# A change to a kernel

A Trainium2 kernel in raw Bass. Each change is traced through the code before it is run; then its result is given, and at the end why.

## The inputs

The reference program's inputs, by name, type and shape:

~~~text
x: float32 [128, 32, 256]
ctx_1024: float32 [128, 257, 256]
mask_1x1xSxS2_bk0: bool [1, 1, 32, 257]
L0_xattn_Wq: float32 [256, 256]
L0_xattn_bq: float32 [256]
L0_xattn_Wk: float32 [256, 256]
L0_xattn_bk: float32 [256]
L0_xattn_Wv: float32 [256, 256]
L0_xattn_bv: float32 [256]
L0_xattn_Wo: float32 [256, 256]
L0_xattn_bo: float32 [256]
L0_attn_W_in: float32 [256, 1024]
L0_attn_b_in: float32 [1024]
L0_attn_conv_w: float32 [512, 1, 4]
L0_attn_conv_b: float32 [512]
L0_attn_A: float32 [512, 16]
L0_attn_C: float32 [512, 16]
L0_attn_Dp: float32 [512]
L0_attn_W_out: float32 [512, 256]
L0_attn_b_out: float32 [256]
L0_ffn_gate_w: float32 [16, 256]
L0_ffn_e_bias: float32 [16]
L0_ffn_gate_proj: float32 [16, 128, 256]
L0_ffn_up_proj: float32 [16, 128, 256]
L0_ffn_down_proj: float32 [16, 256, 128]
L0_ffn_shared_gate_w: float32 [128, 256]
L0_ffn_shared_up_w: float32 [128, 256]
L0_ffn_shared_down_w: float32 [256, 128]
~~~

## The kernel

This version passes the check below. Parts that the changes do not touch are left out, as marked.

~~~python
import concourse.bass as bass
from concourse import mybir
from concourse.alu_op_type import AluOpType as ALU
from contextlib import ExitStack
F32 = mybir.dt.float32
F32R = mybir.dt.float32r
ACT = mybir.ActivationFunctionType
AX = mybir.AxisListType.X
P = 128
BATCH, SEQ, DM = 128, 32, 256
KEYS = 257
HEADS, DK = 16, 16
TOK = BATCH * SEQ
NT = TOK // P
CH = DM // P
BLK = 512
NB = TOK // BLK
TPB = BLK // P
BPB = BLK // SEQ
EI = 512
ECH = EI // P
NS = 16
# ... lines 23 to 29 left out
PAIRS = BATCH // 2
PK = 2 * KEYS
WIN = 258
K_UNITS = tuple((lo, cols, o) for lo, cols in ((0, WIN), (WIN, PK - WIN)) for o in range(CH))
def wait(eng, sem, count):
    if isinstance(count, int) and count <= 0:
        return
    eng.wait_ge(sem, count)
# ... lines 38 to 56 left out
class Mem:
    def __init__(self, nc, ctx, tag):
        self.nc, self.ctx, self.tag = nc, ctx, tag
    def sb(self, name, shape, dt=F32):
        return self.ctx.enter_context(self.nc.sbuf_tensor(f"{self.tag}_{name}", shape, dt))
    def ps(self, name, shape=(P, 512)):
        return self.ctx.enter_context(self.nc.psum_tensor(f"{self.tag}_{name}", list(shape), F32))
# ... lines 64 to 77 left out
class NormStage:
    def __init__(self, nc, m, c, xn, tp, xTh, xTl):
        self.nc, self.c, self.xn, self.tp, self.xTh, self.xTl = nc, c, xn, tp, xTh, xTl
        self.xn_ready, self.tp_ready = m.sem("xn_ready"), m.sem("tp_ready")
        self.hi_ready, self.lo_ready = m.sem("hi_ready"), m.sem("lo_ready")
    def normalise(self, dve, n):
        c = self.c
        wait(dve, self.tp_ready, n)
        for t in range(TPB):
            ti = n * TPB + t
            last = self.nc.vector.tensor_scalar(
                self.xn[:, t * DM:(t + 1) * DM], c["x_tok"][:, bass.ds(ti, 1), :].rearrange("p a d -> p (a d)"),
                c["mv"][:, bass.ds(ti, 1), 0], c["rstd"][:, bass.ds(ti, 1)], ALU.subtract, ALU.mult)
        last.then_inc(self.xn_ready, 1)
    def transposes(self, pe, n):
        pe.wait_ge(self.xn_ready, n + 1)
        wait(pe, self.hi_ready, n * CH)
        wait(pe, self.lo_ready, n * CH)
        for ci in range(CH):
            for t in range(TPB):
                last = self.nc.tensor.transpose(self.tp[ci][:, t * P:(t + 1) * P],
                                                self.xn[:, t * DM + ci * P:t * DM + (ci + 1) * P],
                                                self.c["ident"][:, :])
        last.then_inc(self.tp_ready, 1)
    def high(self, act, n):
        for ci in range(CH):
            act.wait_ge(self.tp_ready, n + 1)
            self.nc.scalar.activation(self.xTh[:, ci, bass.ds(n * BLK, BLK)], self.tp[ci][:, :], ACT.Copy
                                      ).then_inc(self.hi_ready, 1)
    def low(self, dve, n):
        for ci in range(CH):
            cols = bass.ds(n * BLK, BLK)
            dve.wait_ge(self.hi_ready, n * CH + ci + 1)
            self.nc.vector.tensor_tensor(self.xTl[:, ci, cols], self.tp[ci][:, :],
                                         self.xTh[:, ci, cols].bitcast(F32), ALU.subtract
                                         ).then_inc(self.lo_ready, 1)
    def ready(self, pe, n):
        pe.wait_ge(self.lo_ready, (n + 1) * CH)
def set_up(nc, a, c):
    with ExitStack() as ctx:
# ... lines 118 to 137 left out
        def _(act):
# ... lines 139 to 145 left out
            for i in range(3):
                act.wait_ge(w_in[i], 16)
                nc.scalar.activation(c["wh"][:, i, :, :], w_raw[:, i, :, :], ACT.Copy).then_inc(w_high, 1)
# ... lines 149 to 173 left out
        def _(dve):
# ... lines 175 to 194 left out
            for i in range(4):
                dve.wait_ge(x_in[i], 16)
                for t in range(i * XT, (i + 1) * XT):
                    nc.vector.bn_stats(stats[:, t, :], c["x_tok"][:, t, :]).then_inc(stat, 1)
# ... lines 199 to 203 left out
def queries(nc, a, c, xTh, xTl):
    with ExitStack() as ctx:
# ... lines 206 to 209 left out
        norm = NormStage(nc, m, c, m.sb("xn", [P, TPB * DM]), [m.ps(f"tp{i}") for i in range(CH)], xTh, xTl)
# ... lines 211 to 216 left out
        S = {k: m.sem(k) for k in ("last_in", "ctx_in", "v_blk_ready", "last_hi_ready", "last_lo_ready", "v_ready",
                                   "wp_ready", "vw_ready", "vw_out0", "vw_out1", "b_wide_ready", "b_o_ready")}
        q_ready, biased_q, biased = m.sem("q_ready"), m.sem("biased_q"), m.sem("biased")
        block = ctx.enter_context(nc.Block())
        @block.tensor
        def _(pe):
# ... lines 223 to 234 left out
            def block_of_queries(n):
                norm.ready(pe, n)
                cols = bass.ds(n * BLK, BLK)
# ... lines 238 to 262 left out
        def _(act):
            def block_of_queries(n):
                for o in range(CH):
                    act.wait_ge(q_ready, n * CH + o + 1)
                    nc.scalar.activation(c["q"][:, o, bass.ds(n * BLK, BLK)], qp[o][:, :], ACT.Identity,
                                         bias=c["b_qk"][:, 0, o:o + 1]).then_inc(biased_q, 1)
# ... lines 269 to 284 left out
        def _(sp):
            sp.dma_start(last_raw[:, :, :], a["ctx_lastT"]).then_inc(S["last_in"], 16)
            for i in range(2):
                sp.dma_start(c["ctx_raw"][i][:, :, :], a["ctxT"][:, :, i * PK:(i + 1) * PK]).then_inc(S["ctx_in"], 16)
            sp.wait_ge(S["ctx_in"], 32)
            for i in range(NB):
                sp.wait_ge(S["vw_ready"], i + 1)
# ... lines 292 to 295 left out
            for i in range(2):
                sp.wait_ge(S[f"vw_out{i}"], NB // 2 * 64)
        @block.vector
        def _(dve):
# ... lines 300 to 319 left out
            nc.vector.tensor_tensor(c["b_o"][:, :], vp[:, DM:], c["b_o"][:, :], ALU.add).then_inc(S["b_o_ready"], 1)
# ... lines 321 to 328 left out
        def _(pool):
            pool.wait_ge(S["b_o_ready"], 1)
            with pool.Fori(0, NB) as n:
                pool.wait_ge(norm.xn_ready, n + 1)
                xb = c["x_tok"][:, bass.ds(n * TPB, TPB), :]
                nc.gpsimd.tensor_tensor(xb, xb, c["b_o"][:, :].unsqueeze(1).to_broadcast([P, TPB, DM]), ALU.add
                                        ).then_inc(biased, 1)
            pool.wait_ge(biased, NB)
def attention(nc, a, c):
    with ExitStack() as ctx:
# ... lines 339 to 362 left out
        S = {s: m.sem(s) for s in (
            "ctx_in0", "ctx_in1", "ctx_hi_ready", "ctx_lo_ready", "vw_in", "p_zero", "p_last_ready", "p_blk_ready",
            "q_ready", "kp_ready", "k0_ready", "k123_ready", "vp_ready", "v0_ready", "v1_ready", "s_ready", "masked", "exp_ready", "inv_ready",
            "norm_ready", "t_ready", "t_last_ready", "pT0_ready", "pT1_ready",
            "av_ready", "oT_ready", "y_ready", "x_ready", "dve_chain")}
        block = ctx.enter_context(nc.Block())
        turn = [None]
        def arrived(eng, n, par):
            wait(eng, S[f"ctx_in{par}"], (n // 2 if isinstance(n, int) else turn[0] + 2 - par) * 16)
        def load(sp, n, par):
            wait(sp, S["ctx_lo_ready"], n - 1)
            sp.dma_start(ctx_raw[par][:, :, :], a["ctxT"][:, :, bass.ds(n * PK, PK)]
                         ).then_inc(S[f"ctx_in{par}"], 16)
        def load_vw(sp, t):
            wait(sp, S["y_ready"], t)
# ... lines 378 to 422 left out
        def pe_scores(pe, n, b):
# ... lines 424 to 429 left out
            for i in range(4):
                if b == 1:
                    pe.wait_ge(S["masked"], n * 8 + i + 1)
                rows = slice(32 * i, 32 * i + 32)
                for o in range(CH):
                    q = q_now[b][rows, o, :, :].rearrange("p e q -> p (e q)")
                    last = nc.tensor.matmul(sc[i][64 * o:64 * o + 64, 0:KEYS], q,
                                            k[rows, o, b * KEYS:(b + 1) * KEYS], start=True, stop=True,
                                            tile_position=(32 * i, 64 * o))
# ... lines 439 to 452 left out
        def pe_av(pe, n, par, b):
# ... lines 454 to 457 left out
            for g in range(CH):
                for kt in range(2):
                    for j in range(4):
                        hd = slice(g * P + 32 * j, g * P + 32 * j + 32)
                        q0 = j * P + g * 64
                        last = nc.tensor.matmul(ob[b][32 * j:32 * j + 32, g * 64:(g + 1) * 64], v_sb[par][:, b, kt, hd],
                                                pT[b][:, kt, q0:q0 + 64], start=kt == 0, stop=kt == 1,
                                                tile_position=(0, 32 * j))
# ... lines 466 to 475 left out
        def pe_step(pe, n, par):
            first, final = isinstance(n, int) and n == 0, isinstance(n, int) and n == PAIRS - 1
# ... lines 478 to 506 left out
        def act_k(act, n, us):
            for u in us:
                lo, cols, o = K_UNITS[u]
                act.wait_ge(S["kp_ready"], n * 4 + u + 1)
                wait(act, S["s_ready"], n * 8)
                nc.scalar.activation(k[:, o, lo:lo + cols], pj[u % 2][:, 0:cols], ACT.Identity,
                                     bias=c["b_qk"][:, 1, o:o + 1]).then_inc(S["k123_ready"], 1)
# ... lines 514 to 525 left out
        def act_pT(act, n, b):
            act.wait_ge(S["t_ready"], n * 4 + b * 2 + 1)
            wait(act, S["av_ready"], n * 2 + b - 1)
            nc.scalar.activation(pT[b][:, 0, :], sc[2 * b][:, :], ACT.Copy).then_inc(S["pT0_ready"], 1)
# ... lines 530 to 554 left out
        def pool_norm(pool, n, b):
            pool.wait_ge(S["inv_ready"], n * 2 + b + 1)
            nc.gpsimd.tensor_tensor(prob[:, b, :, :], prob[:, b, :, :],
                                    inv[b][:, :].unsqueeze(2).to_broadcast([P, 4, KEYS]), ALU.mult
                                    ).then_inc(S["norm_ready"], 1)
        def pool_q(pool, n, b):
            wait(pool, S["s_ready"], n * 8 - 4 + b * 4)
            q = c["q"][:, :, bass.ds((n * 2 + b) * SEQ, SEQ)]
            nc.gpsimd.tensor_tensor(q_now[b][:, :, :, :], q.unsqueeze(2).to_broadcast([P, CH, 2, SEQ]),
                                    c["odd_even"][:, :].unsqueeze(1).unsqueeze(3).to_broadcast([P, CH, 2, SEQ]),
                                    ALU.mult).then_inc(S["q_ready"], 1)
        def pool_step(pool, n, par, more=True):
# ... lines 567 to 574 left out
        def _(pool):
# ... lines 576 to 581 left out
            with pool.Fori(0, PAIRS // 2 - 2) as j:
# ... lines 583 to 586 left out
        def dve_k(dve, n):
            lo, cols, o = K_UNITS[0]
            dve.wait_ge(S["kp_ready"], n * 4 + 1)
            wait(dve, S["s_ready"], n * 8)
            nc.vector.tensor_scalar(k[:, o, lo:lo + cols], pj[0][:, 0:cols], c["b_qk"][:, 1, o:o + 1], None, ALU.add
# ... lines 592 to 617 left out
        def dve_p_last(dve, n):
            dve.wait_ge(S["norm_ready"], n * 2 + 2)
            wait(dve, S["t_last_ready"], n)
            nc.vector.tensor_tensor(p_last[:, :, :],
                                    prob[:, :, :, KEYS - 1].rearrange("p b g -> p (b g)").unsqueeze(1).to_broadcast([P, 4, 8]),
                                    c["quarter"][:, :].unsqueeze(2).to_broadcast([P, 4, 8]), ALU.mult
                                    ).then_inc(S["p_last_ready"], 1)
        def dve_p_blk(dve, n, par):
            dve.wait_ge(S["t_last_ready"], n + 1)
            if par == 0:
                dve.wait_ge(S["p_zero"], 1)
                wait(dve, S["y_ready"], n // 2 if isinstance(n, int) else turn[0] + 1)
            rows = slice(32 * par, 32 * par + 32)
            nc.vector.tensor_tensor(p_blk[rows, 64 * par:64 * par + 64].rearrange("p (b q) -> p b q", b=2),
                                    last_ps[rows, :].unsqueeze(1).to_broadcast([32, 2, SEQ]),
                                    c["batch_rows"][rows, :].unsqueeze(2).to_broadcast([32, 2, SEQ]), ALU.mult
                                    ).then_inc(S["p_blk_ready"], 1)
        def dve_o(dve, ch, n, par, b):
            dve.wait_ge(S["av_ready"], n * 2 + b + 1)
            o = ob[b][:, 0:P].rearrange("p (g e q) -> p g e q", g=CH, e=2)
            ch.link(nc.vector.tensor_scalar(o_even[b][:, :, :], o[:, :, 0, :], c["odd_even"][:, 0:1], None, ALU.mult))
            if b == 0 and par == 0:
                wait(dve, S["y_ready"], n // 2 if isinstance(n, int) else turn[0] + 1)
            q0 = (par * 2 + b) * SEQ
            nc.vector.scalar_tensor_tensor(out=oT[:, :, q0:q0 + SEQ], in0=o[:, :, 1, :], scalar=c["odd_even"][:, 1:2],
                                           in1=o_even[b][:, :, :], op0=ALU.mult, op1=ALU.add
                                           ).then_inc(S["oT_ready"], 1)
        def dve_x(dve, t):
            dve.wait_ge(S["y_ready"], t + 1)
            xt = c["x_tok"][:, bass.ds(t, 1), :].rearrange("p a d -> p (a d)")
            nc.vector.tensor_tensor(xt, yb, xt, ALU.add).then_inc(S["x_ready"], 1)
        def dve_stats(dve, ch, t, part):
            if part == 0:
                dve.wait_ge(S["x_ready"], t + 1)
                settle(nc, spot[0:1, 8:9])
                xt = c["x_tok"][:, bass.ds(t, 1), :].rearrange("p a d -> p (a d)")
                ch.add(nc.vector.bn_stats(stats[:, :], xt))
            elif part == 1:
# ... lines 656 to 658 left out
            else:
                ch.sync()
                ch.add(nc.vector.tensor_reduce(c["mv"][:, bass.ds(t, 1), :].rearrange("p a d -> p (a d)"),
                                               mv_tile[:, :].unsqueeze(2), AX, ALU.add))
        def dve_step(dve, ch, n, par, k_next=True):
            first = isinstance(n, int) and n == 0
            tile = None if first or par == 1 else n // 2 - 1 if isinstance(n, int) else turn[0]
            before = None if isinstance(n, int) and n < 3 or par == 0 else (n - 3) // 2 if isinstance(n, int) else turn[0]
            dve_v(dve, n, par, 0)
            dve_mask_max(dve, n, 0)
            if not first:
# ... lines 670 to 678 left out
            if before is not None:
                for part in range(3):
                    dve_stats(dve, ch, before, part)
# ... lines 682 to 687 left out
        def _(dve):
# ... lines 689 to 692 left out
            first = ch.n
            with dve.Fori(0, PAIRS // 2 - 2) as j:
                per = 4 + 3
                ch.at(j * per + first)
                turn[0] = j
                dve_step(dve, ch, j * 2 + 2, 0)
                dve_step(dve, ch, j * 2 + 3, 1)
                assert ch.n == per
            ch.at(first + per * (PAIRS // 2 - 2))
            dve_step(dve, ch, PAIRS - 2, 0)
            dve_step(dve, ch, PAIRS - 1, 1, False)
            for b in range(2):
                dve_o(dve, ch, PAIRS - 1, 1, b)
            dve_p_blk(dve, PAIRS - 1, 1)
            dve_x(dve, NT - 1)
            for part in range(3):
                dve_stats(dve, ch, NT - 1, part)
            ch.sync()
HALF = 2
HB = NB // HALF
HTOK = TOK // HALF
HBATCH = BATCH // HALF
WG, WD = 2 * CH * P, DM
def recurrent(nc, a, c, xTh, xTl):
    with ExitStack() as ctx:
# ... lines 718 to 736 stand in the diff
        HY = BLK // 2
        rstd_dve, rstd_act = inverse_deviation(nc, m, c)
# ... lines 739 to 751 stand in the diff
        @block.tensor
        def _(pe):
            def product(bank, e, cols):
                for ci in range(CH):
                    last = split_matmul(nc, bank[:, :], (c["wih"][:, ci, e * P:(e + 1) * P],
                                                         c["wil"][:, ci, e * P:(e + 1) * P]),
                                        (xTh[:, ci, cols], xTl[:, ci, cols]), ci == 0, ci == CH - 1)
                return last
            def inputs(g, before=None, more=True):
                norm.ready(pe, g)
                for j in range(ECH):
                    wait(pe, S["x_part"], g * ECH + j - 1)
                    product(proj[j % 2], j, bass.ds(g * BLK, BLK)).then_inc(S["proj_ready"], 1)
                    if j == 1 and more:
                        norm.transposes(pe, g + 1)
                    if j == 2 and before is not None:
                        state_inputs(before)
            def state_inputs(g):
# ... lines 770 to 791 stand in the diff
                    wait(pe, S["x_ready"], g * TPB + t - 1)
                    for j in range(ECH):
# ... lines 794 to 819 stand in the diff
        def _(act):
            cv = c["cols"]
            def inputs(g, before=None, steps=None, more=True):
                cols = bass.ds(g * BLK, BLK)
                for j in range(ECH):
                    act.wait_ge(S["proj_ready"], g * ECH + j + 1)
                    wait(act, S["conv_ready"], g * ECH + j - 1)
                    nc.scalar.activation(xpad[j % 2][:, :, TAPS - 1:TAPS - 1 + SEQ],
                                         proj[j % 2][:, :].rearrange("p (b s) -> p b s", s=SEQ), ACT.Identity,
                                         bias=cv[:, j:j + 1]).then_inc(S["x_part"], 1)
                    if steps is not None:
                        recur(0, steps, j * 2)
                    act.wait_ge(S["x_part"], g * ECH + j + 1)
                    nc.scalar.activation(conv[:, j, cols].rearrange("p (b s) -> p b s", s=SEQ), xpad[j % 2][:, :, 0:SEQ],
                                         ACT.Identity, bias=cv[:, 8 + j:9 + j],
                                         scale=cv[:, 12 + j * TAPS:13 + j * TAPS]).then_inc(S["conv_start"], 1)
# ... lines 836 to 866 stand in the diff
                    nc.scalar.activation(proj[j % 2][:, :], proj[j % 2][:, :], ACT.Sigmoid,
                                         bias=cv[:, ECH + j:ECH + j + 1]).then_inc(S["sig_ready"], 1)
                    if steps is not None:
                        recur(1, steps, j * 2)
                        recur(1, steps, j * 2 + 1)
            def gated_block(g, part):
                act.wait_ge(S["gated"], g * ECH + ECH)
                wait(act, S["op_ready"], (g - 1) * TPB + part * 2 + 2)
                nc.scalar.activation(y[:, :, part * HY:(part + 1) * HY], conv[:, :, bass.ds(g * BLK + part * HY, HY)],
                                     ACT.Copy).then_inc(S["y_ready"], 1)
            rstd_act(act)
            for i in range(CH):
# ... lines 879 to 926 stand in the diff
            cv = c["cols"]
            def convolution(g, turned=True, normalised=True):
                for j in range(ECH):
                    if j == 2 and turned:
                        norm.low(dve, g + 1)
                        if normalised:
                            norm.normalise(dve, g + 2)
                    dve.wait_ge(S["conv_start"], g * ECH + j + 1)
                    acc = conv[:, j, bass.ds(g * BLK, BLK)].rearrange("p (b s) -> p b s", s=SEQ)
                    for i in range(1, TAPS):
                        if i > 1:
                            dve.wait_ge(S["conv_step"], (g * ECH + j) * (TAPS - 2) + i - 1)
                        ins = nc.vector.scalar_tensor_tensor(
                            out=acc, in0=xpad[j % 2][:, :, i:i + SEQ],
                            scalar=cv[:, 12 + j * TAPS + i:13 + j * TAPS + i], in1=acc, op0=ALU.mult, op1=ALU.add)
                        ins.then_inc(S["conv_ready"] if i == TAPS - 1 else S["conv_step"], 1)
# ... lines 943 to 949 stand in the diff
                    dve.wait_ge(S["sig_ready"], g * ECH + j + 1)
                    dve.wait_ge(S["dir_ready"], g * ECH + j + 1)
                    nc.vector.tensor_tensor(part, proj[j % 2][:, :], part, ALU.mult).then_inc(S["gated"], 1)
            def outputs(g, ts):
# ... lines 954 to 961 stand in the diff
                    settle(nc, spot[0:1, (t % 2) * 2:(t % 2) * 2 + 1])
                    nc.vector.bn_stats(stats[:, :], xt).then_inc(S["stat_step"], 1)
                    dve.wait_ge(S["stat_step"], ti * 3 + 1)
                    settle(nc, spot[0:1, (t % 2) * 2 + 1:(t % 2) * 2 + 2])
                    nc.vector.bn_aggr(mv_tile[:, :], stats[:, :]).then_inc(S["stat_step"], 1)
                    dve.wait_ge(S["stat_step"], ti * 3 + 2)
                    nc.vector.tensor_copy(c["mv"][:, bass.ds(ti, 1), :].rearrange("p a d -> p (a d)"), mv_tile[:, :]
                                          ).then_inc(S["stat_step"], 1)
            rstd_dve(dve)
            norm.normalise(dve, 0)
            for i in range(CH):
# ... lines 973 to 979 stand in the diff
                convolution(g)
            convolution(NB - 2, True, False)
            convolution(NB - 1, False)
            gated(0, (0, 1, 2, 3))
            with dve.Fori(1, NB) as g:
                for js in ((0, 1), (2, 3)):
                    gated(g, js)
                    outputs(g - 1, js)
            outputs(NB - 1, (0, 1, 2, 3))
            dve.wait_ge(S["stat_step"], NT * 3)
def routing(nc, a, c, xTh, xTl):
    with ExitStack() as ctx:
        m = Mem(nc, ctx, "rt")
        gw_raw = m.sb("gw_raw", [P, CH, P])
        gwh, gwl = m.sb("gwh", [P, CH, P], F32R), m.sb("gwl", [P, CH, P], F32R)
        e_bias = m.sb("e_bias", [P, NE])
        logT = m.sb("logT", [NE, TOK])
        score, choice = m.sb("score", [P, NT, NE]), m.sb("choice", [P, NT, NE])
        beats = [m.sb(f"beats{i}", [P, NT, NE]) for i in range(3)]
# ... lines 999 to 1001 left out
        norm = [m.sb(f"norm{i}", [P, NT]) for i in range(2)]
        weight = c["weight"][:, :, :]
        rstd_dve, rstd_act = inverse_deviation(nc, m, c)
        norm_block = NormStage(nc, m, c, m.sb("xn", [P, TPB * DM]), [m.ps(f"tp{i}") for i in range(CH)], xTh, xTl)
        lg = [m.ps(f"lg{i}") for i in range(2)]
        tk = m.ps("tk")
        w_raw = m.sb("w_raw", [P, WG + WD])
        w_hi, w_lo = m.sb("w_hi", [P, WG + WD], F32R), m.sb("w_lo", [P, WG + WD], F32R)
        act_g, up_sb = ([m.sb(f"{k}{i}", [P, BLK]) for i in range(2)] for k in ("act_g", "up_sb"))
        h = m.sb("h", [P, BLK])
        h_hi, h_lo = m.sb("h_hi", [P, BLK], F32R), m.sb("h_lo", [P, BLK], F32R)
        y_sb = m.sb("y_sb", [P, TPB * DM])
        gp, up, yp = [lg[0], m.ps("gp1")], [lg[1], m.ps("up1")], norm_block.tp
        S = {k: m.sem(k) for k in ("gw_in", "bias_in", "zeroed", "gw_ready", "lg_ready", "logT_ready", "tk_ready",
                                   "score_ready", "chain", "w_in", "w_ready", "g_ready", "u_ready", "act_ready", "up_ready",
                                   "h_ready", "h_hi_ready", "h_lo_ready", "y_ready", "y_read", "x_ready", "next_in")}
        block = ctx.enter_context(nc.Block())
        @block.sync
        def _(sp):
            sp.wait_ge(S["zeroed"], 1)
            sp.dma_start(gw_raw[:, :, 0:NE], a["gate_wT"].rearrange("(c p) n -> p c n", p=P)).then_inc(S["gw_in"], 16)
            sp.dma_start(e_bias[:, :], a["e_bias"]).then_inc(S["bias_in"], 16)
            sp.dma_start(w_raw[:, :], a["w_exp"][0]).then_inc(S["w_in"], 16)
            for e in range(2):
                sp.dma_start(c["w_raw"][e][:, :], a["w_exp"][e + 1]).then_inc(S["next_in"], 16)
            sp.wait_ge(S["next_in"], 32)
        LATE = NB - 4
        def add(pool, b):
            pool.wait_ge(S["y_read"], b + 1)
            xb = c["x_tok"][:, b * TPB:(b + 1) * TPB, :].rearrange("p t d -> p (t d)")
            pool.tensor_tensor(xb, xb, y_sb[:, :], ALU.add).then_inc(S["x_ready"], 1)
        @block.gpsimd
        def _(pool):
# ... lines 1035 to 1042 left out
            for b in range(NB):
                pool.wait_ge(S["act_ready"], b + 1)
                pool.wait_ge(S["up_ready"], b + 1)
                wait(pool, S["h_lo_ready"], b)
                pool.tensor_tensor(h[:, :], act_g[b % 2][:, :], up_sb[b % 2][:, :], ALU.mult).then_inc(S["h_ready"], 1)
# ... lines 1048 to 1055 left out
        def _(pe):
            norm_block.transposes(pe, 0)
            pe.wait_ge(S["gw_ready"], 2)
            for n in range(NB):
# ... lines 1060 to 1063 left out
                for ci in range(CH):
                    cols = slice(n * BLK, (n + 1) * BLK)
                    last = split_matmul(nc, lg[n % 2][:, :], (gwh[:, ci, :], gwl[:, ci, :]),
                                        (xTh[:, ci, cols], xTl[:, ci, cols]), ci == 0, ci == CH - 1)
# ... lines 1068 to 1073 left out
            def down(b):
# ... lines 1075 to 1078 left out
                for t in range(TPB):
                    hs = slice(t * P, (t + 1) * P)
                    last = split_matmul(nc, yp[t // 2][:, t % 2 * DM:(t % 2 + 1) * DM], (h_hi[:, hs], h_lo[:, hs]),
# ... lines 1082 to 1084 left out
            def gate_and_up(b):
                cols = slice(b * BLK, (b + 1) * BLK)
                for kind, bank, done, read in ((0, gp, "g_ready", "act_ready"), (1, up, "u_ready", "up_ready")):
                    wait(pe, S[read], b - 1)
                    for ci in range(CH):
                        w0 = (kind * CH + ci) * P
                        last = split_matmul(nc, bank[b % 2][:, :], (w_hi[:, w0:w0 + P], w_lo[:, w0:w0 + P]),
                                            (xTh[:, ci, cols], xTl[:, ci, cols]), ci == 0, ci == CH - 1)
# ... lines 1093 to 1100 left out
        def _(act):
            rstd_act(act)
            norm_block.high(act, 0)
            for n in range(NB):
# ... lines 1105 to 1107 left out
                nc.scalar.activation(logT[:, n * BLK:(n + 1) * BLK], lg[n % 2][0:NE, :], ACT.Copy
# ... lines 1109 to 1112 left out
            def read_out(b):
                act.wait_ge(S["y_ready"], b + 1)
                wait(act, S["x_ready"], b)
                for i in range(2):
                    last = nc.scalar.activation(y_sb[:, i * BLK:(i + 1) * BLK], yp[i][:, :], ACT.Copy)
                last.then_inc(S["y_read"], 1)
            def gate_and_up(b):
                wait(act, S["h_ready"], b - 1)
                act.wait_ge(S["g_ready"], b + 1)
                nc.scalar.activation(act_g[b % 2][:, :], gp[b % 2][:, :], ACT.Silu).then_inc(S["act_ready"], 1)
                act.wait_ge(S["u_ready"], b + 1)
                nc.scalar.activation(up_sb[b % 2][:, :], up[b % 2][:, :], ACT.Copy).then_inc(S["up_ready"], 1)
            gate_and_up(0)
            for b in range(NB):
                if b + 1 < NB:
                    gate_and_up(b + 1)
                act.wait_ge(S["h_ready"], b + 1)
                wait(act, S["y_ready"], b)
                nc.scalar.activation(h_hi[:, :], h[:, :], ACT.Copy).then_inc(S["h_hi_ready"], 1)
# ... lines 1132 to 1134 left out
        def _(dve):
# ... lines 1136 to 1201 left out
            for b in range(LATE, NB):
                dve.wait_ge(S["y_ready"], b + 1)
                for i in range(2):
                    xb = c["x_tok"][:, b * TPB + 2 * i:b * TPB + 2 * i + 2, :].rearrange("p t d -> p (t d)")
# ... lines 1206 to 1208 left out
def experts(nc, a, c, xTh, xTl, out):
    with ExitStack() as ctx:
# ... lines 1211 to 1219 left out
        up = [m.ps(f"up{i}") for i in range(2)]
        yp = m.ps("yp", (P, TPB, DM))
        S = {k: m.sem(k) for k in ("w_in0", "w_in1", "w_hi_ready", "w_lo_ready", "g_ready", "u_ready",
# ... lines 1223 to 1225 left out
        def over_experts(eng, first, other, end):
            def expert(e, par):
                first(e, par)
                other(e, 1, par, 1)
                with eng.Fori(1, NB // 2) as k:
# ... lines 1231 to 1233 left out
            with eng.Fori(0, NE // 2 - 1) as k:
# ... lines 1235 to 1237 left out
            end()
# ... lines 1239 to 1241 left out
        def _(sp):
            def load(e, par):
                if not isinstance(e, int):
                    e = sp.snap(e)
                wait(sp, S["w_lo_ready"], e - 1)
                sp.dma_start(w_raw[par][:, :], a["w_exp"][bass.ds(e + 1, 1), :, :].rearrange("a p n -> (a p) n")
                             ).then_inc(S[f"w_in{par}"], 16)
            with sp.Fori(1, NE // 2) as k:
                load(k * 2, 0)
                load(k * 2 + 1, 1)
            for b in range(NB):
                sp.wait_ge(S["x_ready"], of(NE - 1, b) + 1)
                sp.dma_start(out[b * BLK:(b + 1) * BLK, :].rearrange("(t p) d -> p t d", p=P),
                             c["x_tok"][:, b * TPB:(b + 1) * TPB, :]).then_inc(S["stored"], 16)
            sp.wait_ge(S["stored"], NB * 16)
        @block.tensor
        def _(pe):
            def up_products(e, b, par, bpar):
                i = of(e, b)
                wait(pe, S["act_ready"], i - 1)
                wait(pe, S["h_ready"], i - 1)
                cols = bass.ds(b * BLK, BLK)
                for kind, bank, done in ((0, gp[bpar], "g_ready"), (1, up[bpar], "u_ready")):
                    for ci in range(CH):
                        w0 = (kind * CH + ci) * P
                        last = split_matmul(nc, bank[:, :], (w_hi[par][:, w0:w0 + P], w_lo[par][:, w0:w0 + P]),
                                            (xTh[:, ci, cols], xTl[:, ci, cols]), ci == 0, ci == CH - 1)
                    last.then_inc(S[done], 1)
            def down_product(i, par, bpar):
# ... lines 1271 to 1273 left out
                for t in range(TPB):
                    hs = slice(t * P, (t + 1) * P)
                    last = split_matmul(nc, yp[:, t, :], (h_hi[bpar][:, hs], h_lo[bpar][:, hs]),
                                        (w_hi[par][:, WG:WG + WD], w_lo[par][:, WG:WG + WD]), True, True)
                last.then_inc(S["y_ready"], 1)
            def first(e, par):
                pe.wait_ge(S["w_lo_ready"], e + 1)
                up_products(e, 0, par, 0)
                if not (isinstance(e, int) and e == 0):
# ... lines 1283 to 1286 left out
            over_experts(pe, first, other, lambda: down_product(NE * NB - 1, 1, 1))
        @block.scalar
        def _(act):
            def split(e, par):
                wait(act, S["w_in%d" % par], pair_of(e) * 16)
                wait(act, S["y_ready"], (e - 1) * NB)
                nc.scalar.activation(w_hi[par][:, :], w_raw[par][:, :], ACT.Copy).then_inc(S["w_hi_ready"], 1)
            def block_of(i, bpar):
                act.wait_ge(S["g_ready"], i + 1)
                wait(act, S["h_ready"], i)
                nc.scalar.activation(act_g[:, :], gp[bpar][:, :], ACT.Silu).then_inc(S["act_ready"], 1)
                act.wait_ge(S["h_ready"], i + 1)
                wait(act, S["y_ready"], i - 1)
                nc.scalar.activation(h_hi[bpar][:, :], h[bpar][:, :], ACT.Copy).then_inc(S["h_hi_ready"], 1)
            def pair_of(e):
                return e // 2 if isinstance(e, int) else half[0]
            half = [0]
            def expert(e, par, more=True):
# ... lines 1305 to 1308 left out
                with act.Fori(1, NB // 2) as k:
# ... lines 1310 to 1313 left out
            with act.Fori(0, NE // 2 - 1) as k:
                half[0] = k + 1
                expert(k * 2 + 1, 1)
                half[0] = k + 1
# ... lines 1318 to 1320 left out
        def _(pool):
# ... lines 1322 to 1325 left out
            with pool.Fori(0, NE * NB // 2) as k:
# ... lines 1327 to 1329 left out
        def _(dve):
# ... lines 1331 to 1335 left out
            def hidden(i, bpar):
                dve.wait_ge(S["act_ready"], i + 1)
                dve.wait_ge(S["u_ready"], i + 1)
                wait(dve, S["h_lo_ready"], i - 1)
                nc.vector.tensor_tensor(h[bpar][:, :], act_g[:, :], up[bpar][:, :], ALU.mult).then_inc(S["h_ready"], 1)
            def add(e, i, b):
                dve.wait_ge(S["y_ready"], i + 1)
                for t in range(TPB):
                    ti = b * TPB + t
                    xt = c["x_tok"][:, bass.ds(ti, 1), :].rearrange("p a d -> p (a d)")
                    last = nc.vector.scalar_tensor_tensor(
                        out=xt, in0=yp[:, t, :],
                        scalar=c["weight"][:, bass.ds(ti, 1), bass.ds(e, 1)].rearrange("p a b -> p (a b)"), in1=xt,
                        op0=ALU.mult, op1=ALU.add)
                last.then_inc(S["x_ready"], 1)
            def expert(e, par, more=True):
                i0 = of(e, 0)
                hidden(i0, 0)
                if not (isinstance(e, int) and e == 0):
# ... lines 1355 to 1359 left out
                with dve.Fori(1, NB // 2) as k:
# ... lines 1361 to 1366 left out
            with dve.Fori(0, NE // 2 - 1) as k:
# ... lines 1368 to 1371 left out
def build(nc, a, out):
    with ExitStack() as ctx:
        m = Mem(nc, ctx, "g")
        c = {"x_tok": m.sb("x_tok", [P, NT, DM]), "mv": m.sb("mv", [P, NT, 2]), "rstd": m.sb("rstd", [P, NT]),
             "ident": m.sb("ident", [P, P])}
        with ExitStack() as actx:
            ma = Mem(nc, actx, "c")
            for name, shape, dt in (
                    ("head_rows", [P, 8], F32), ("odd_even", [P, 2], F32),
                    ("quarter", [P, 4], F32), ("query_of", [P, SEQ], F32), ("batch_rows", [64, 2], F32),
                    ("mask_add", [P, KEYS], F32), ("b_qk", [P, 2, CH], F32),
                    ("b_v", [P, CH], F32), ("b_o", [P, DM], F32), ("w_o", [P, CH, DM], F32),
                    ("wh", [P, 3, CH, DM], F32R), ("wl", [P, 3, CH, DM], F32R),
                    ("q", [P, CH, TOK], F32)):
                c[name] = ma.sb(name, shape, dt)
            c["ctx_raw"] = [ma.sb(f"ctx_raw{i}", [P, CH, PK]) for i in range(2)]
            set_up(nc, a, c)
            with ExitStack() as tctx:
                mt = Mem(nc, tctx, "xt1")
                xTh, xTl = mt.sb("xTh", [P, CH, TOK], F32R), mt.sb("xTl", [P, CH, TOK], F32R)
                queries(nc, a, c, xTh, xTl)
            attention(nc, a, c)
# ... lines 1394 to 1400 stand in the diff
            xTh, xTl = mr.sb("xTh", [P, CH, TOK], F32R), mr.sb("xTl", [P, CH, TOK], F32R)
            recurrent(nc, a, c, xTh, xTl)
        with ExitStack() as ectx:
            me = Mem(nc, ectx, "e")
            xTh, xTl = me.sb("xTh", [P, CH, TOK], F32R), me.sb("xTl", [P, CH, TOK], F32R)
            c["weight"] = me.sb("weight", [P, NT, NE])
            c["w_raw"] = [me.sb(f"w_raw{i}", [P, WG + WD]) for i in range(2)]
            routing(nc, a, c, xTh, xTl)
            experts(nc, a, c, xTh, xTl, out)
def kernel(**inputs):
    import numpy as np
    import concourse.bacc as bacc
    from concourse.bass_utils import run_bass_kernel_spmd as run
    def f(name):
        return np.asarray(inputs[name])
    def padded_bytes(v):
        return np.pad(v.view(np.uint8)[..., None], ((0, 0), (0, 0), (0, 3))).view(np.int32)[..., 0]
    def per_row(v, n):
        return v.reshape(n, P).T
    arrays = {
        "x": f("x").reshape(TOK, DM),
# ... lines 1422 to 1427 left out
        "b_o": np.broadcast_to(f("L0_xattn_bo"), (P, DM)),
# ... lines 1429 to 1431 left out
    gate, up, down = (np.concatenate([f(f"L0_ffn_shared_{s}")[None], f(f"L0_ffn_{r}")])
                      for s, r in (("gate_w", "gate_proj"), ("up_w", "up_proj"), ("down_w", "down_proj")))
    arrays |= {
        "W_in": f("L0_attn_W_in"), "A": f("L0_attn_A"), "C_T": f("L0_attn_C").T, "W_out": f("L0_attn_W_out"),
        "b_out": np.broadcast_to(f("L0_attn_b_out"), (P, DM)),
        "cols": np.concatenate([per_row(f("L0_attn_b_in"), 8), per_row(f("L0_attn_conv_b"), ECH),
                                f("L0_attn_conv_w").reshape(ECH, P, TAPS).transpose(1, 0, 2).reshape(P, -1),
                                per_row(f("L0_attn_Dp"), ECH)], axis=1),
        "gate_wT": f("L0_ffn_gate_w").T, "e_bias": np.broadcast_to(f("L0_ffn_e_bias"), (P, NE)),
        "w_exp": np.concatenate([transposed(gate).reshape(NE + 1, P, -1), transposed(up).reshape(NE + 1, P, -1),
# ... lines 1442 to 1447 left out
    a["vw"] = nc.dram_tensor("vw", (NT, 64, DM), F32, kind="Internal").ap()
    out = nc.dram_tensor("out", (TOK, DM), F32, kind="ExternalOutput").ap()
    build(nc, a, out)
    r = run(nc, [arrays], core_ids=[0])
    return np.asarray(r.results[0]["out"]).reshape(BATCH, SEQ, DM)
~~~

## The check

Each version is built for the chip and then run in the instruction-level simulator with its race detector on. The run must end, and the outputs must be finite and agree with the reference within bounds. A version can fail by a data race, a semaphore race, a deadlock, NaN or inf, wrong values, a read of memory that it has not written, or a refusal by the build. The simulator fills memory that was never written with NaN and refuses most reads of bytes that still belong to an earlier tile.

## Change 1, to the kernel above

~~~diff
--- before.py
+++ after.py
@@ -718,19 +718,17 @@
         m = Mem(nc, ctx, "rec")
         xpad = [m.sb(f"xpad{i}", [P, BPB, SEQ + TAPS - 1]) for i in range(2)]
         conv = m.sb("conv", [P, ECH, TOK])
-        state = m.sb("state", [P, HTOK])
-        rows = [slice(half * 32, half * 32 + NS) for half in range(HALF)]
-        h_block = m.sb("h_block", [NS, BLK])
-        step_sum = m.sb("step_sum", [P, HBATCH])
+        state = m.sb("state", [P, NB, P])
+        step_sum = m.sb("step_sum", [P, HBATCH // TPB])
         y = m.sb("y", [P, ECH, BLK])
         spot = m.sb("spot", [1, 4])
         stats, mv_tile = m.sb("stats", [P, 6]), m.sb("mv_tile", [P, 2])
         proj = [m.ps(f"proj{i}") for i in range(2)]
-        up = m.ps("up", (NS, 512))
-        yp = [m.ps(f"yp{i}") for i in range(2)]
+        yp = [m.ps(f"yp{i}") for i in range(ECH)]
+        up = yp[2][:, 0:P]
         op = [m.ps(f"op{i}") for i in range(2)]
         S = {k: m.sem(k) for k in ("proj_ready", "x_part", "conv_start", "padded", "conv_step", "conv_ready",
-                                   "up_ready", "u_ready", "sum_ready", "h_ready", "h_block_ready", "gate_ready",
+                                   "up_ready", "u_ready", "sum_ready", "h_ready", "A_zero", "gate_ready",
                                    "sig_ready", "yp_ready",
                                    "dir_ready", "gated", "y_ready", "op_ready", "x_ready", "biased", "stat_step")}
         block = ctx.enter_context(nc.Block())
@@ -739,13 +737,16 @@
         w_in = [m.sem(f"w_in{i}") for i in range(CH)]
         w_raw = conv[:, ECH - 1, HTOK:].rearrange("p (c n) -> p c n", c=CH)
         rest_in, w_high, w_low = m.sem("rest_in"), m.sem("w_high"), m.sem("w_low")
-        norm = NormStage(nc, m, c, y[:, 0:2, :].rearrange("p a n -> p (a n)"), yp, xTh, xTl)
+        norm = NormStage(nc, m, c, y[:, 0:2, :].rearrange("p a n -> p (a n)"), yp[0:CH], xTh, xTl)
         @block.sync
         def _(sp):
             for i in range(CH):
                 sp.dma_start(w_raw[:, i, :], a["W_in"][i * P:(i + 1) * P, :]).then_inc(w_in[i], 16)
-            for name, src in (("A", a["A"].rearrange("(c p) n -> p c n", p=P)), ("C_T", a["C_T"]),
-                              ("w_out", a["W_out"].rearrange("(c p) n -> p c n", p=P)), ("cols", a["cols"]),
+            sp.wait_ge(S["A_zero"], 1)
+            sp.dma_start(c["A"][:, :, 0:NS], a["A"].rearrange("(c p) n -> p c n", p=P)).then_inc(rest_in, 16)
+            for q in range(TPB):
+                sp.dma_start(c["C_T"][32 * q:32 * q + NS, :], a["C_T"]).then_inc(rest_in, 16)
+            for name, src in (("w_out", a["W_out"].rearrange("(c p) n -> p c n", p=P)), ("cols", a["cols"]),
                               ("b_out", a["b_out"])):
                 dst = c[name]
                 sp.dma_start(dst[tuple([slice(None)] * len(dst.shape))], src).then_inc(rest_in, 16)
@@ -770,22 +771,29 @@
                 pe.wait_ge(S["conv_ready"], g * ECH + ECH)
                 wait(pe, S["u_ready"], g)
                 for j in range(ECH):
-                    last = nc.tensor.matmul(up[:, :], c["A"][:, j, :], conv[:, j, bass.ds(g * BLK, BLK)],
-                                            start=j == 0, stop=j == ECH - 1)
+                    for q in range(TPB):
+                        last = nc.tensor.matmul(up[32 * q:32 * q + 32, :], c["A"][:, j, :],
+                                                conv[:, j, g * BLK + q * P:g * BLK + (q + 1) * P], start=j == 0,
+                                                stop=j == ECH - 1, tile_position=(0, 32 * q))
                 last.then_inc(S["up_ready"], 1)
             def gates(g, js):
                 for j in js:
-                    if isinstance(g, int) and g == 0 and j < 2:
+                    if g == 0 and j < 2:
                         pe.wait_ge(S["x_part"], NB * ECH - 1 + j)
                     else:
                         pe.wait_ge(S["gated"], g * ECH + j - 1)
                     product(proj[j % 2], ECH + j, bass.ds(g * BLK, BLK)).then_inc(S["gate_ready"], 1)
-            def direct(g, js):
-                pe.wait_ge(S["h_block_ready"], g + 1)
-                for j in js:
-                    wait(pe, S["dir_ready"], g * ECH + j - 1)
-                    nc.tensor.matmul(yp[j % 2][:, :], c["C_T"][:, j * P:(j + 1) * P], h_block[:, :], start=True, stop=True
-                                     ).then_inc(S["yp_ready"], 1)
+            def direct(g, half):
+                pe.wait_ge(S["h_ready"], (half + 1) * SEQ)
+                wait(pe, S["dir_ready"], g * ECH)
+                for turn in range(ECH):
+                    for q in range(TPB):
+                        j = (q + turn) % ECH
+                        last = nc.tensor.matmul(yp[j][:, q * P:(q + 1) * P],
+                                                c["C_T"][32 * q:32 * q + NS, j * P:(j + 1) * P],
+                                                state[32 * q:32 * q + NS, g, :],
+                                                start=True, stop=True, tile_position=(32 * q, 0))
+                last.then_inc(S["yp_ready"], 1)
             def outputs(g, ts):
                 pe.wait_ge(S["y_ready"], g * 2 + ts[0] // 2 + 1)
                 for t in ts:
@@ -794,26 +802,27 @@
                         last = nc.tensor.matmul(op[t % 2][:, 0:DM], y[:, j, t * P:(t + 1) * P], c["w_out"][:, j, :],
                                                 start=j == 0, stop=j == ECH - 1)
                     last.then_inc(S["op_ready"], 1)
-            def step(g):
-                for js in ((0, 1), (2, 3)):
-                    gates(g, js)
-                    direct(g, js)
-                    outputs(g - 1, js)
+            def step(g, half):
+                gates(g, (0, 1))
+                direct(g, half)
+                outputs(g - 1, (0, 1))
+                gates(g, (2, 3))
+                outputs(g - 1, (2, 3))
             norm.transposes(pe, 0)
             pe.wait_ge(w_low, CH)
-            pe.wait_ge(rest_in, 5 * 16)
+            pe.wait_ge(rest_in, 8 * 16)
             inputs(0)
-            with pe.Fori(1, NB - 1) as g:
+            for g in range(1, NB - 1):
                 inputs(g, g - 1)
             inputs(NB - 1, NB - 2, False)
             gates(0, (0, 1))
             state_inputs(NB - 1)
-            direct(0, (0, 1))
+            pe.wait_ge(S["u_ready"], NB)
+            direct(0, 0)
             gates(0, (2, 3))
-            direct(0, (2, 3))
-            step(1)
-            with pe.Fori(2, NB) as g:
-                step(g)
+            step(1, 0)
+            for g in range(2, NB):
+                step(g, g // HB)
             outputs(NB - 1, (0, 1))
             outputs(NB - 1, (2, 3))
         @block.scalar
@@ -836,31 +845,25 @@
                     if j == 1 and more:
                         norm.high(act, g + 1)
                     if j == 2 and before is not None:
-                        state_inputs(before, half_now[0])
+                        state_inputs(before)
                     if steps is not None:
                         recur(0, steps, j * 2 + 1)
-            half_now = [0]
-            def state_inputs(g, half):
+            def state_inputs(g):
                 act.wait_ge(S["up_ready"], g + 1)
-                nc.scalar.activation(state[rows[half], bass.ds((g - half * HB) * BLK, BLK)], up[:, :], ACT.Copy
+                nc.scalar.activation(state[:, bass.ds(g, 1), :].rearrange("p a n -> p (a n)"), up, ACT.Copy
                                      ).then_inc(S["u_ready"], 1)
-            def block_of_states(g, half):
-                wait(act, S["yp_ready"], g * ECH)
-                act.wait_ge(S["h_ready"], (half + 1) * SEQ)
-                nc.scalar.activation(h_block[:, :], state[rows[half], bass.ds((g - half * HB) * BLK, BLK)], ACT.Copy
-                                     ).then_inc(S["h_block_ready"], 1)
             def recur(half, base, i):
                 s = base + i
                 if isinstance(s, int) and s < 0:
                     return
-                hs = state[rows[half], :].rearrange("n (b s) -> n b s", s=SEQ)
+                hs = state[:, half * HB:(half + 1) * HB, :].rearrange("p g (b s) -> p (g b) s", s=SEQ)
                 if isinstance(s, int) and s == 0:
                     act.wait_ge(S["u_ready"], (half + 1) * HB)
                     nc.scalar.activation(hs[:, :, 0], hs[:, :, 0], ACT.Tanh).then_inc(S["h_ready"], 1)
                 else:
                     act.wait_ge(S["sum_ready"], half * (SEQ - 1) + s)
                     nc.scalar.activation(hs[:, :, bass.ds(s, 1)].rearrange("n b s -> n (b s)"),
-                                         step_sum[rows[half], :], ACT.Tanh).then_inc(S["h_ready"], 1)
+                                         step_sum[:, :], ACT.Tanh).then_inc(S["h_ready"], 1)
             def gates(g, js, steps=None):
                 for j in js:
                     act.wait_ge(S["gate_ready"], g * ECH + j + 1)
@@ -879,48 +882,58 @@
                 act.wait_ge(w_in[i], 16)
                 nc.scalar.activation(c["wih"][:, i, :], w_raw[:, i, :], ACT.Copy).then_inc(w_high, 1)
             act.wait_ge(S["padded"], 2)
-            act.wait_ge(rest_in, 5 * 16)
+            act.wait_ge(rest_in, 8 * 16)
             norm.high(act, 0)
             inputs(0)
             with act.Fori(1, HB) as g:
                 inputs(g, g - 1)
             inputs(HB, HB - 1, -5)
-            half_now[0] = 1
             with act.Fori(1, HB - 1) as q:
                 inputs(q + HB, q + HB - 1, q * 8 - 5)
             inputs(NB - 1, NB - 2, (HB - 1) * 8 - 5, False)
             for i in range(5):
                 recur(0, SEQ - 5, i)
-            block_of_states(0, 0)
             gates(0, (0, 1))
-            state_inputs(NB - 1, 1)
+            state_inputs(NB - 1)
             gates(0, (2, 3), -4)
             gated_block(0, 0)
             gated_block(0, 1)
             for i in range(4):
                 recur(1, 4, i)
             with act.Fori(1, HB) as g:
-                block_of_states(g, 0)
                 gates(g, (0, 1, 2, 3), g * 8)
                 gated_block(g, 0)
                 gated_block(g, 1)
             with act.Fori(HB, NB) as g:
-                block_of_states(g, 1)
                 gates(g, (0, 1, 2, 3))
                 gated_block(g, 0)
                 gated_block(g, 1)
         @block.gpsimd
         def _(pool):
+            pool.memset(c["A"][:, :, :], 0.0).then_inc(S["A_zero"], 1)
             pool.memset(xpad[0][:, :, 0:TAPS - 1], 0.0).then_inc(S["padded"], 1)
             pool.memset(xpad[1][:, :, 0:TAPS - 1], 0.0).then_inc(S["padded"], 1)
-            for half in range(HALF):
-                hs = state[rows[half], :].rearrange("n (b s) -> n b s", s=SEQ)
-                with pool.Fori(1, SEQ) as s:
+            def sums(half, first, end):
+                hs = state[:, half * HB:(half + 1) * HB, :].rearrange("p g (b s) -> p (g b) s", s=SEQ)
+                with pool.Fori(first, end) as s:
                     pool.wait_ge(S["h_ready"], s + half * SEQ)
-                    nc.gpsimd.tensor_tensor(step_sum[rows[half], :],
-                                            hs[:, :, bass.ds(s, 1)].rearrange("n b s -> n (b s)"),
+                    nc.gpsimd.tensor_tensor(step_sum[:, :], hs[:, :, bass.ds(s, 1)].rearrange("n b s -> n (b s)"),
                                             hs[:, :, bass.ds(s - 1, 1)].rearrange("n b s -> n (b s)"), ALU.add
                                             ).then_inc(S["sum_ready"], 1)
+            def bias(n):
+                pool.wait_ge(norm.xn_ready, n + 1)
+                xb = c["x_tok"][:, bass.ds(n * TPB, TPB), :]
+                nc.gpsimd.tensor_tensor(xb, xb, c["b_out"][:, :].unsqueeze(1).to_broadcast([P, TPB, DM]), ALU.add
+                                        ).then_inc(S["biased"], 1)
+            pool.wait_ge(rest_in, 8 * 16)
+            with pool.Fori(0, NB - 2) as n:
+                bias(n)
+            sums(0, 1, 5)
+            bias(NB - 2)
+            sums(0, 5, 13)
+            bias(NB - 1)
+            sums(0, 13, SEQ)
+            sums(1, 1, SEQ)
         @block.vector
         def _(dve):
             dve.wait_ge(S["padded"], 2)
@@ -943,7 +956,7 @@
             def gated(g, js):
                 for j in js:
                     part = conv[:, j, bass.ds(g * BLK, BLK)]
-                    dve.wait_ge(S["yp_ready"], g * ECH + j + 1)
+                    dve.wait_ge(S["yp_ready"], g + 1)
                     nc.vector.scalar_tensor_tensor(
                         out=part, in0=part, scalar=cv[:, 28 + j:29 + j],
                         in1=yp[j % 2][:, :], op0=ALU.mult, op1=ALU.add).then_inc(S["dir_ready"], 1)
@@ -954,8 +967,7 @@
                 for t in ts:
                     ti = g * TPB + t
                     xt = c["x_tok"][:, bass.ds(ti, 1), :].rearrange("p a d -> p (a d)")
-                    nc.vector.tensor_tensor(xt, xt, c["b_out"][:, :], ALU.add).then_inc(S["biased"], 1)
-                    dve.wait_ge(S["biased"], ti + 1)
+                    dve.wait_ge(S["biased"], NB)
                     dve.wait_ge(S["op_ready"], ti + 1)
                     nc.vector.tensor_tensor(xt, op[t % 2][:, 0:DM], xt, ALU.add).then_inc(S["x_ready"], 1)
                     dve.wait_ge(S["x_ready"], ti + 1)
@@ -973,7 +985,7 @@
                 dve.wait_ge(w_high, i + 1)
                 nc.vector.tensor_tensor(c["wil"][:, i, :], w_raw[:, i, :], c["wih"][:, i, :].bitcast(F32),
                                         ALU.subtract).then_inc(w_low, 1)
-            dve.wait_ge(rest_in, 5 * 16)
+            dve.wait_ge(rest_in, 8 * 16)
             norm.normalise(dve, 1)
             norm.low(dve, 0)
             with dve.Fori(0, NB - 2) as g:
@@ -1394,7 +1406,7 @@
         with ExitStack() as rctx:
             mr = Mem(nc, rctx, "r")
             for name, shape, dt in (
-                    ("A", [P, ECH, NS], F32), ("C_T", [NS, EI], F32), ("w_out", [P, ECH, DM], F32),
+                    ("A", [P, ECH, 32], F32), ("C_T", [P, EI], F32), ("w_out", [P, ECH, DM], F32),
                     ("cols", [P, 32], F32), ("b_out", [P, DM], F32),
                     ("wih", [P, CH, 2 * EI], F32R), ("wil", [P, CH, 2 * EI], F32R)):
                 c[name] = mr.sb(name, shape, dt)
~~~

### Trace

1. The diff, hunk by hunk.
 - Buffers: `state` becomes [P, NB, P]; `rows` and `h_block` go; `step_sum` is [P, 16]; `yp` has four PSUM banks; `up` is `yp[2][:, 0:P]`; `A_zero` replaces `h_block_ready`.
 - Norm and sync: `NormStage` takes `yp[0:CH]`; `A` is loaded after a zero fill; `C_T` is loaded four times at partitions 32q.
 - PE: `state_inputs` is column tiled; `direct` is row tiled into `yp[j]`, with one `yp_ready` per block; `step` is reordered; loops over `g` are unrolled.
 - ScalarE: `state_inputs` copies [P, 128]; `block_of_states` goes; `recur` covers all partitions; `rest_in` is awaited at 8*16.
 - Pool: memset of `A`, `sums` in pieces, `bias` for eight blocks.
 - DVE: `gated` waits `yp_ready` g + 1; `outputs` waits `biased` NB; `rest_in` changes.
 - Build: `A` is [P, ECH, 32], `C_T` is [P, EI].

2. Space. PSUM: proj 2 + yp 4 + op 2 = 8 banks, the whole of the eight, assuming `inverse_deviation` takes none (its body is left out). SBUF: `state` falls from 8192 to 4096 bytes per partition, `h_block` frees 2048, and `A` grows from 256 to 512. It shrinks overall.

3. Loads. Does `rest_in` reach 128? A 1 + C_T 4 + w_out, cols, b_out 3 = 8 DMAs of 16 each. All waits ask for the full total, so the sharing of one semaphore cannot mislead them. `A` columns 16..31 come from the memset; the DMA to columns 0..15 waits `A_zero` 1. `C_T` rows 32q+16..32q+31 are unwritten, but `direct` reads only `32 * q:32 * q + NS`.

4. `state_inputs`. For q = 0..3, `up[32q:32q+32]` takes A's 32 columns against 128 columns of `conv`. The start flag at j = 0 clears bits only in the written quadrant (the Trainium skill's PSUM page), so groups interleaved over q do not disturb each other. All 128 partitions are written, so ScalarE's full copy reads nothing unwritten. The overwrite at g + 1 waits `u_ready` g + 1. Padding rows hold zero, and tanh and sums keep them zero.

5. The shape of `recur`. `state[:, half*4:(half+1)*4, :]` gives g stride 128, b stride 32 with four b: 16 merged entries, matching `step_sum` [P, 16]. Four quadrants times 16 gives 64 batches, which is HBATCH. At s = 1, ScalarE waits `sum_ready` 1, Pool waits `h_ready` 1. At s = 31 in half 1, ScalarE waits `sum_ready` 62 and Pool waits `h_ready` 63. Overwriting `step_sum` for s + 1 waits the tanh of s. Half 0 needs `u_ready` 4, given by `state_inputs(3)` just ahead on ScalarE. Ordered.

6. Could Pool's `bias` calls block the recurrence?
 - `bias(0..5)` needs `xn_ready` 6, which is `normalise(5)` in `convolution(3)`; ScalarE first needs a sum in `inputs(4)` at j = 3, by which time its work for that convolution has been issued.
 - `bias(6)` stands before s = 5, needed in `inputs(5)` at j = 1; `normalise(6)` is in `convolution(4)`, fed by `inputs(4)` and transposes(5) in PE's `inputs(4)`.
 - `bias(7)` stands before s = 13, needed in `inputs(6)` at j = 1; `normalise(7)` is in `convolution(5)`.
 No cycle. Each bias follows the normalise that reads the same `x_tok` block, and DVE waits `biased` 8 before touching it. Eight increments exist.

7. Reuse of the norm and up banks by `direct(0, 0)`. PE passed `norm.ready(NB-1)`, hence `lo_ready` 16, so the readers of `yp[0]` and `yp[1]` are done. `pe.wait_ge(S["u_ready"], NB)` closes the last ScalarE read of `up` in `yp[2]`. Bank `yp[3]` has no earlier user. `h_ready` 32 covers half 0, and g = 4..7 wait 64 through `g // HB`.

8. Row tiles in `direct`. Turn 0 sends q = 0..3 to banks 0..3, turn 1 to banks 1, 2, 3, 0, and so on. Columns are q*128..q*128+127, disjoint, each with start and stop, so clearing bits loses no data. Can two row tiles be in one bank at once? Turn 1's q = 0 writes bank 1 just after turn 0's q = 1. The Trainium skill's PSUM page says that different row tiles must not write one bank together; three other matmuls or fewer lie between such pairs. A small conflict risk on overlap stays open; the code has no wait there.

9. Semaphore counts from `direct` to `gated`. The last matmul increments `yp_ready` once, and the TensorE page says matmuls complete in program order. DVE waits g + 1: at g = 0 it is 1, at g = 7 it is 8. `direct(g)` waits `dir_ready` 4g, so all four reads of the previous block are over. PE's `gates(g, (2, 3))` needs `gated` 4g + 1 and 4g + 2, which DVE reaches after `direct(g)`. For g = 1, `gated(1, (0, 1))` precedes `outputs(0, (0, 1))` on DVE, and PE issues `direct(1)` before `outputs(0)`. No deadlock.

10. Does `gated` read the bank that `direct` filled for its j? The writer is `nc.tensor.matmul(yp[j][:, q * P:(q + 1) * P], ...)` with `c["C_T"][..., j * P:(j + 1) * P]`, j = 0..3. The reader still has `in1=yp[j % 2][:, :]`. By hand at g = 0:
 - j = 0 reads `yp[0]`, j = 1 reads `yp[1]`: right.
 - j = 2 reads `yp[0]`, the product for channels 0..127, where channels 256..383 are in `yp[2]`.
 - j = 3 reads `yp[1]`, where `yp[3]` is meant.
 Previously `direct` wrote `yp[j % 2]`, in turn with the reads, so the index agreed. Now no line moves `yp[2]` or `yp[3]` anywhere, and they are never read by `gated`. The same happens at g = 3 and g = 7.

11. Would this raise anything earlier? `yp[0]` is fully written and ordered by `yp_ready`, so there is no race, NaN or unwritten read. Half of the 512 channels receive another channel's recurrent output, which passes the sigmoid gate and `w_out` into `x_tok`, then routing and experts.

12. Forecast. The certain fault is the bank index of step 10, present on every schedule, giving finite but wrong numbers. The only rival is the row-tile overlap of step 8, which is possible rather than certain and would surface sooner as a bank conflict. Wrong values are expected.

Verdict before the run: it gives wrong values (chance of passing: 4 in 100).

### Result

The version failed with a data race.

~~~text
PsumBankConflict: PSUM bank conflict (core 0): PE WRITE(rec_yp1) and the earlier PE WRITE(rec_yp1) both use PSUM bank 3, partitions 0-31, and nothing orders them: the earlier instruction is PE instruction #7932 and engine PE is only synchronized with PE instructions through #7930. PSUM collision: two Tensor Engine matmuls from different row tiles (stationary operands at SBUF partitions 32 and 0, tiling mode 32x128) write the same PSUM bank quadrant (partitions 0-127 and 0-127) without ordering. The PE array runs different row tiles of one tiling mode concurrently; on trn2 this is NRT error 1004 (PSUM_COLLISION) at 4 or more fp32 columns per matmul and silently wrong sums at 1-2 columns.
Prior Instruction I-3249 :  PE Matmult out=[dt.float32@rec_yp1_set+128:[[512, 128], [1, 128]]] in=[dt.float32@rec_state_set+32768:[[1024, 16], [1, 128]], dt.float32@r_C_T_set+16512:[[512, 16], [1, 128]]] start_tensor_calc=True stop_tensor_calc=True tile_size=(32, 128) tile_position=(32, 0) 
Current Instruction I-3252 :  PE Matmult out=[dt.float32@rec_yp1_set:[[512, 128], [1, 128]]] in=[dt.float32@rec_state_set:[[1024, 16], [1, 128]], dt.float32@r_C_T_set+128:[[512, 16], [1, 128]]] start_tensor_calc=True stop_tensor_calc=True tile_size=(32, 128) tile_position=(0, 0) 
~~~

## Trying a fix

Step 8 names this fault: in `rec_yp1`, I-3249 is turn 0, q = 1 and I-3252 is turn 1, q = 0, with no wait between. Each turn must finish before the next. The line `in1=yp[j % 2]` of step 10 is mended too.

~~~diff
--- before.py
+++ after.py
@@ -788,4 +788,6 @@
                 wait(pe, S["dir_ready"], g * ECH)
                 for turn in range(ECH):
+                    if turn > 0:
+                        pe.wait_ge(S["yp_ready"], g * ECH + turn)
                     for q in range(TPB):
                         j = (q + turn) % ECH
@@ -794,5 +796,5 @@
                                                 state[32 * q:32 * q + NS, g, :],
                                                 start=True, stop=True, tile_position=(32 * q, 0))
-                last.then_inc(S["yp_ready"], 1)
+                    last.then_inc(S["yp_ready"], 1)
             def outputs(g, ts):
                 pe.wait_ge(S["y_ready"], g * 2 + ts[0] // 2 + 1)
@@ -957,8 +959,8 @@
                 for j in js:
                     part = conv[:, j, bass.ds(g * BLK, BLK)]
-                    dve.wait_ge(S["yp_ready"], g + 1)
+                    dve.wait_ge(S["yp_ready"], g * ECH + ECH)
                     nc.vector.scalar_tensor_tensor(
                         out=part, in0=part, scalar=cv[:, 28 + j:29 + j],
-                        in1=yp[j % 2][:, :], op0=ALU.mult, op1=ALU.add).then_inc(S["dir_ready"], 1)
+                        in1=yp[j][:, :], op0=ALU.mult, op1=ALU.add).then_inc(S["dir_ready"], 1)
                     dve.wait_ge(S["sig_ready"], g * ECH + j + 1)
                     dve.wait_ge(S["dir_ready"], g * ECH + j + 1)
~~~

Within a turn the four row tiles use four banks, and each later turn waits for the last matmul of the turn before. `yp_ready` rises by 4 per block, so DVE waits for 4g + 4, and the next block is held by `dir_ready`. The count ends at 32, and no buffer is added. `yp[j]` gives each channel group its product. The remaining risk is a fault later in the kernel that the first stop hid. Chance of passing: 87 in 100.

The patched version passed the check.

The run confirms the two mends together: waits between turns, and `yp[j]` in `gated`. Neither mend was tested alone, and the patched version was not run on a chip. The patch cures the conflict and keeps the row tiling. It gives up overlap at the turn borders. "Each turn must finish before the next" asks for more than the rule does: turn 1, q = 0 needs only turn 0, q = 1 to be over.

## Why change 1 failed

The rule comes from the Trainium skill's PSUM page: matmuls of different row tiles must not write one PSUM bank together. Issue order does not separate them, and disjoint columns do not help, because the rule goes by bank and quadrant. Before the change `direct` used one stationary start partition, 0, so it had no second row tile.

The second fault has a plain rule: a reader must index its banks as the writer does. The old pair shared `yp[j % 2]`; the change moved only the writer.

A chip would be harmed by the first fault too: the PSUM page measured error 1004 for such writes at 4 or more columns, and these have 128.

The trace in hindsight. Step 8 found the cause, the rule and the missing wait. Step 12 then ranked it as "possible rather than certain". That assumed a conflict needs an unlucky overlap, although nothing in `direct` orders the row tiles and the first call, `direct(0, 0)`, already contains the pair.

The spacing in step 8 was also miscounted. Turn 0, q = 1, 2, 3 have their banks written again after two matmuls, but the bank of q = 0 is written again after six, so "three other matmuls or fewer" is false.

Step 11 asked whether anything is raised earlier, but looked only at the order through `yp_ready`, not at PE against itself.

Step 10's fault is real in the printed code: `in1=yp[j % 2][:, :]` never reads `yp[2]` or `yp[3]`. Its sentence that no line moves `yp[2]` anywhere is too wide, since ScalarE's `state_inputs` copies `up`, which is `yp[2][:, 0:P]`; it holds only for the products of `direct`. Its wrong values were not run, because the conflict stopped the failing version first. The patched version mends that line as well, so no run shows the index fault alone.

To carry over. When a change splits a matmul over row tiles, list which bank and which quadrants each `tile_position` row writes. If two row tiles of one tiling mode reach one quadrant of one bank and no semaphore wait or explicit drain makes the later write follow the earlier one's completion, treat it as a fault and not as a small risk, even when the output columns are disjoint.
